# A change to a kernel

A Trainium2 kernel in raw Bass. Each change is traced through the code before it is run; then its result is given, and at the end why.

## The inputs

From the reference program:

~~~python
kernel_name = 'mk_early_fusion_d1_tok_img768_r4_f5ef48'
~~~

The reference program's inputs, by name, type and shape:

~~~text
x: float32 [16, 3, 224, 224]
txt: float32 [16, 128, 192]
L0_tok_W: float32 [192, 768]
L0_tok_b: float32 [192]
L0_tok_class_token: float32 [1, 192]
L0_tok_pos_embed: float32 [197, 192]
L0_attn_W_qkv: float32 [192, 576]
L0_attn_b_qkv: float32 [576]
L0_ffn_Wg: float32 [128, 192]
L0_ffn_e_bias: float32 [128]
L0_ffn_W_gate_up: float32 [128, 192, 928]
L0_ffn_W_down: float32 [128, 464, 192]
L0_ffn_Wsg: float32 [192, 928]
L0_ffn_Wsu: float32 [192, 928]
L0_ffn_Wsd: float32 [928, 192]
~~~

## The kernel

This version passes the check below. Parts that the changes do not touch are left out, as marked.

~~~python
import math
from contextlib import ExitStack
import concourse.bass as bass
from concourse import mybir
F32 = mybir.dt.float32
F32R = mybir.dt.float32r
BF16 = mybir.dt.bfloat16
I32 = mybir.dt.int32
WIDTH_OF = {F32: 4, F32R: 4, I32: 4, BF16: 2}
ALU = mybir.AluOpType
ACT = mybir.ActivationFunctionType
B = 16
# ... lines 13 to 16 left out
DA = 128
DB = D - DA
TXT = 128
IMG = NPATCH + 1
S = IMG + TXT
SP = S + 1
T = B * S
TL = [128, 128, S - 256]
E = 128
K = 6
I = 464
IS = 928
CAP = 192
CH = CAP // 2
F = 116
EM = I // F
FM = IS // 128
LAST = IS - 128 * FM
SM = FM + 1
# ... lines 36 to 38 left out
WIDTH = 384
TILES = WIDTH // 128
AHEAD = ((0, 208, 2), (208, WIDTH, 3), (208 + WIDTH, WIDTH, 3))
BASE = 208 + 2 * WIDTH
ALONE = 1
PACKED = 2
PACKED_BANKS = (0, 6, 5, 0, 6, 5, 1, 0)
PACKED_FREE = (0, 0, 0, 1, 2, 3, 0, 4)
BEHIND = (T - BASE) // WIDTH
AHEAD_TILES = sum(t for _, _, t in AHEAD)
ROWS = T + CAP + WIDTH
TOGETHER = E + 1
MORE = 2 * (E + 1)
AT = 3 * (E + 1)
ADD_TO = AT + E // 2
TABLES = ADD_TO + E // 2
# ... lines 55 to 61 left out
PIECE = 2 * IS // PIECES
SPLIT_AT = (2 + PIECES, 2 + PIECES + FM // 2)
EPS = 1e-5
SCALE = 2.5
ABOVE = 200.0
# ... lines 67 to 72 left out
def wait_apart(eng, passed, *waits):
    for sem, v in waits:
        if not isinstance(v, int) or v > 0:
            eng.wait_ge(sem, v)
            eng.sem_inc(passed, 1)
def by_turns(n):
    return bass.ds((n % 2) * 3, 3)
def build(nc, xp, txt, wtok, wgu, wdn, wsg, wsu, wsd, w_first, c_base, c_late,
          c_cum, c_up, c_ident, c_iota, c_ecol, c_rest, c_rest_col, c_tables, out):
    yw = nc.dram_tensor("yw_rows", (T + CAP, YW), F32, kind="Internal").ap()
    crow = nc.dram_tensor("count_rows", (E, B, SP), BF16, kind="Internal").ap()
    acc = out
    with ExitStack() as ctx:
        def keep(name, shape, dt=F32):
            return ctx.enter_context(nc.sbuf_tensor(name, shape, dt))
        def sem(name):
            return ctx.enter_context(nc.semaphore(name))
        psum = [ctx.enter_context(nc.psum_tensor(f"bank{i}", [128, 512], F32)) for i in range(8)]
        all_hiA = keep("all_hiA", [128, T], F32R)
        all_loA = keep("all_loA", [128, T], F32R)
        all_B = keep("all_B", [128, T], F32R)
# ... lines 94 to 97 left out
        s_hi = keep("s_hi", [128, 2, 2 * IS], F32R)
        s_lo = keep("s_lo", [128, 2, 2 * IS], F32R)
        s_dn = keep("s_dn", [128, FM, 2 * D], F32R)
        s_dl = keep("s_dl", [3 * LAST, D], F32R)
        tables = keep("tables", [1, TABLES], I32)
# ... lines 103 to 111 left out
        sb = Region(start).place
        images = Region(start)
        sb = images.place
# ... lines 115 to 121 left out
        raw_sd = sb("raw_sd", [128, FM, D])
# ... lines 123 to 132 left out
        yT_B = sb("yT_B", [DB + 1, S])
        q_A = sb("q_A", [128, S])
        q_B = sb("q_B", [DB + 1, S])
# ... lines 136 to 163 left out
        for i, y, hiA, loA, st in ((1, y1, y1_hiA, y1_loA, y1_B), (2, y2, y2_hiA, y2_loA, y2_B)):
            norm.append(dict(
# ... lines 166 to 171 left out
                s_hi=sem(f"y{i}T_hi_ready"), s_lo=sem(f"y{i}T_split"), bankA=psum[5 if i == 1 else 3],
# ... lines 173 to 180 left out
        def first_part(at, cols, rows=128):
            return first[0:rows, at:at + cols]
# ... lines 183 to 193 left out
        sb = chunks.place
        s_in_hi = sb("s_in_hi", [128, FM, WIDTH], F32R)
        s_in_lo = sb("s_in_lo", [128, FM, WIDTH], F32R)
        chunks.at = from_addend
# ... lines 198 to 204 left out
        sb = experts.place
# ... lines 206 to 213 left out
        sb = weights_split.place
# ... lines 215 to 217 left out
        sb = lists.place
        active = sb("active", [128, 1])
        rank = sb("rank", [128, 2])
        idle_a = sb("idle_a", [128, 1])
        idle = sb("idle", [128, 1])
        diff = sb("diff", [128, 1])
        place = sb("place", [128, 1])
        pick = sb("pick", [128, E])
        order = sb("order", [1, LIST], I32)
        n_active = sb("n_active", [1, 1], I32)
        counts = [sb(f"counts{p}", [B, SP], BF16) for p in range(2)]
        reach = sb("reach", [B, CAP])
        image = sb("image", [B, CAP], BF16)
        le = sb("le", [CH, S], BF16)
        before = sb("before", [CH, 2])
        tok = sb("tok", [CH, 2])
        past = sb("past", [CH, 2])
        slot_no = sb("slot_no", [CH, 2])
        slot_tok = sb("slot_tok", [CH, LIST, 2], I32)
        get_idx = [sb(f"get_idx{p}", [CH, 2], I32) for p in range(2)]
        put_idx = sb("put_idx", [CH, 2], I32)
# ... lines 239 to 244 stand in the diff
        sc_ps = [psum[6][:, 0:S], psum[7][:, 0:S - 128], psum[7][0:TL[2], S - 128:S - 128 + TL[2]]]
        def turns(n):
            return room[:, bass.ds(n % 2, 1)], room[:, bass.ds((n + 1) % 2, 1)]
        passed = sem("passed")
        w_in = sem("w_in")
        base_in = sem("base_in")
        base_set = sem("base_set")
        first_in = sem("first_in")
        ident_in = sem("ident_in")
        late_in = sem("late_in")
        cum_in = sem("cum_in")
        keep_in = sem("keep_in")
        v_hi_set = sem("v_hi_set")
        m_set = sem("m_set")
        m_hi_set = sem("m_hi_set")
        g_hi_set = sem("g_hi_set")
        qv_lo_set = sem("qv_lo_set")
        late_set = sem("late_set")
        pool_set = sem("pool_set")
        patch_in = sem("patch_in")
        t1_in = sem("t1_in")
# ... lines 266 to 294 left out
        big_out = sem("big_out")
# ... lines 296 to 307 left out
        def up_banks(m, alone):
            if alone == PACKED:
                bank = psum[PACKED_BANKS[m]]
                return bank[:, 0:AHEAD[0][1]], bank[:, AHEAD[0][1]:2 * AHEAD[0][1]]
            return gu_ps if alone and m % 2 else (sg_ps, su_ps)
        def down_bank(t, alone):
            if alone and t % 2:
                return psum[2] if alone == PACKED else dn_ps
# ... lines 316 to 325 left out
        cr_in = [sem(f"cr_in{p}") for p in range(2)]
        reach_ready = sem("reach_ready")
        image_ready = sem("image_ready")
        cnt_mm = sem("cnt_mm")
        le_ready = sem("le_ready")
        tok_ready = sem("tok_ready")
        past_ready = sem("past_ready")
        idx_ready = sem("idx_ready")
        get_idx_ready = sem("get_idx_ready")
        x_in = [sem(f"x_in{p}") for p in range(2)]
        wslot_ready = sem("wslot_ready")
        xT_mm = sem("xT_mm")
        x_hi = sem("x_hi_ready")
        x_split = sem("x_split")
        raw_in = [sem(f"raw_in{p}") for p in range(2)]
        down_in = [sem(f"down_in{p}") for p in range(2)]
        gu_hi_ready = sem("gu_hi_ready")
        gu_split = sem("gu_split")
        gu_mm = sem("gu_mm")
        gate_ready = sem("gate_ready")
        inter_ready = sem("inter_ready")
        dn_mm = sem("dn_mm")
# ... lines 348 to 353 stand in the diff
        s_gate_ready = sem("s_gate_ready")
        s_inter_ready = sem("s_inter_ready")
        s_hi_ready = sem("s_in_hi_ready")
        s_lo_ready = sem("s_in_lo_ready")
        s_half_ready = sem("s_half_ready")
        s_rows_ready = sem("s_rows_ready")
        N_AHEAD = len(AHEAD)
        ADDED_AHEAD = 16 * N_AHEAD
        PER_PAIR = 16 * 5
        def load_order(eng, n):
            return eng.value_load(order[0:1, bass.ds(n, 1)], min_val=0, max_val=E - 1)
        def load_active(eng):
            eng.wait_ge(order_ready, 1)
            return eng.value_load(n_active[0:1, 0:1], min_val=K, max_val=E)
        def load_pairs(eng, n_act):
            return eng.value_load(tables[0:1, bass.ds(n_act, 1)], min_val=K // 2, max_val=E // 2)
        def load_first(eng, n_act):
            return eng.value_load(tables[0:1, bass.ds(n_act + TOGETHER, 1)], min_val=K // 2, max_val=BEHIND - 1)
        def load_more(eng, n_act):
            return eng.value_load(tables[0:1, bass.ds(n_act + MORE, 1)], min_val=0, max_val=E // 2 - BEHIND + 1)
        def arrivals(j, n, p, per):
            return j * per + ((n - p) // 2 + 1) * per
        def tiles_before(o):
            if isinstance(o, int) and o <= N_AHEAD:
                return sum(t for _, _, t in AHEAD[:o])
            return AHEAD_TILES + (o - N_AHEAD) * TILES
        with nc.Block() as block:
            @block.sync
            def _(sp):
                def load(n):
                    wait_apart(sp, passed, (tok_mm, n))
                    sp.dma_start(patches[:, :, 1:IMG], xp[n, :, :, :]).then_inc(patch_in, 16)
                    wait_apart(sp, passed, (h0_ready, n))
                    sp.dma_start(addend[IMG - 128:128, 1, :], txt[n, 0:256 - IMG, :]).then_inc(t1_in, 16)
                    wait_apart(sp, passed, (h0_txt, n))
                    sp.dma_start(txt2[0:TL[2], :], txt[n, 256 - IMG:TXT, :]).then_inc(t2_in, 16)
                def store_residual(n):
                    wait_apart(sp, passed, (h1_ready, n + 1))
                    rows = acc[bass.ds(n * S, S), :]
                    sp.dma_start(rows[0:256, :].rearrange("(t p) c -> p t c", p=128), h1[:, 0:2, :]).then_inc(h1_out, 16)
                    sp.dma_start(rows[256:S, :], h1[0:TL[2], 2, :]).then_inc(h1_out, 16)
                def store_rows(buf, n, cols, out_sem):
                    rows = yw[bass.ds(n * S, S), cols]
                    sp.dma_start(rows[0:256, :].rearrange("(t p) c -> p t c", p=128), buf[:, 0:2, :]).then_inc(out_sem, 16)
                    sp.dma_start(rows[256:S, :], buf[0:TL[2], 2, :]).then_inc(out_sem, 16)
                def store_weights(n):
                    wait_apart(sp, passed, (w_ready, n + 1))
                    store_rows(w_rows, n, slice(D, YW), w_out)
                def store_counts(n):
                    wait_apart(sp, passed, (ct_ready, n + 1))
                    sp.dma_start(crow[:, bass.ds(n, 1), :].rearrange("e o t -> e (o t)"), countT[:, :]).then_inc(ct_out, 16)
                def store_normed(n):
                    wait_apart(sp, passed, (n2["s_y"], n + 1))
                    store_rows(y2, n, slice(0, D), y_out)
                    wait_apart(sp, passed, (n2["s_lo"], n + 1))
                    for big, own in ((all_hiA, n2["hiA"]), (all_loA, n2["loA"]), (all_B, n2["st"])):
                        sp.dma_start(big[:, bass.ds(n * S, S)].bitcast(F32), own[:, 0:S].bitcast(F32)).then_inc(big_out, 16)
# ... lines 411 to 423 left out
                for h in range(2):
                    sp.dma_start(yw[T + h * CH:T + (h + 1) * CH, :], zero[:, :]).then_inc(pad_out, 16)
                    sp.dma_start(acc[T + h * CH:T + (h + 1) * CH, :], zero[:, 0:D]).then_inc(pad_out, 16)
                load(2)
                columns = ((wsg, slice(0, IS), 0), (wsu, slice(IS - LAST, IS), IS), (wsu, slice(0, IS - LAST), UP))
                def load_shared(half, parts=range(3)):
                    for w, part, col in [columns[i] for i in parts]:
                        dst = raw_s[:, col:col + part.stop - part.start]
                        if half == 0:
                            sp.dma_start(dst, w[0:DA, part]).then_inc(s_in, 16)
                        else:
                            sp.dma_start(dst[0:DB, :], w[DA:D, part]).then_inc(s_in, 16)
                            sp.dma_start(dst[DB:128, :], w[DA:D, part]).then_inc(s_in, 16)
                def step(n, shared=None):
                    store_residual(n)
                    if not isinstance(n, int) or n < B - 3:
                        load(n + 3)
                    if not isinstance(n, int) or n > 0:
                        store_counts(n - 1)
                    if shared is not None:
                        load_shared(1, shared)
                    store_normed(n)
                    if not isinstance(n, int) or n > 0:
                        store_weights(n - 1)
                step(0)
                sp.wait_ge(late_set, 2)
                load_shared(0)
                sp.dma_start(raw_sd[:, :, :], wsd[0:128 * FM, :].rearrange("(c p) n -> p c n", p=128)).then_inc(s_down_in, 16)
                for i in range(3):
                    sp.dma_start(raw_sl[i * LAST:(i + 1) * LAST, :], wsd[128 * FM:IS, :]).then_inc(s_down_in, 16)
                with sp.Fori(1, SPLIT_AT[0]) as i:
                    step(i)
                wait_apart(sp, passed, (s_hi_set, PIECES), (s_lo_set, PIECES))
                for i in range(3):
                    step(SPLIT_AT[0] + i, [i])
                with sp.Fori(SPLIT_AT[0] + 3, B - 3) as i:
                    step(i)
                for n in range(B - 3, B - 1):
                    step(n)
                store_residual(B - 1)
                store_counts(B - 2)
# ... lines 465 to 470 stand in the diff
                    e = load_order(sp, 2 * j + n)
                    sp.dma_start(counts[n % 2][:, :], crow[e, :, :]).then_inc(cr_in[n % 2], 16)
                def load_weights(j, n, first=False):
                    if not first:
                        wait_apart(sp, passed, (gu_split, 4 * j + 2 * n - 2))
                    e = load_order(sp, 2 * j + n)
                    raw = raw_gu[n % 2]
                    sp.dma_start(raw[:, 0, :], wgu[e, 0:DA, :]).then_inc(raw_in[n % 2], 16)
                    sp.dma_start(raw[0:DB, 1, :], wgu[e, DA:D, :]).then_inc(raw_in[n % 2], 16)
                    sp.dma_start(raw[DB:128, 1, :], wgu[e, DA:D, :]).then_inc(raw_in[n % 2], 16)
                def load_down(j, n, first=False):
                    if not first:
                        wait_apart(sp, passed, (dn_mm, 2 * j + n - 1))
                    e = load_order(sp, 2 * j + n)
                    sp.dma_start(down_w[n % 2][:, :, :],
                                 wdn[e, :, :].rearrange("(c p) n -> p c n", p=F)).then_inc(down_in[n % 2], 16)
                sp.wait_ge(order_ready, 1)
                sp.wait_ge(ct_out, 16 * B)
                load_counts(0, 0, True)
                load_counts(0, 1, True)
                store_weights(B - 1)
                sp.wait_ge(pv_mm, B)
                load_weights(0, 0, True)
                load_weights(0, 1, True)
                load_down(0, 0, True)
# ... lines 496 to 511 stand in the diff
                pool.tensor_scalar(c["ve"][:, :], c["mv"][:, :, 1], EPS, None, ALU.add)
                pool.tensor_scalar(c["below"][:, :], c["mv"][:, :, 0], -1.0, None, ALU.mult).then_inc(c["s_ve"], 1)
                wait_apart(pool, passed, (c["s_ve"], n + 1), (c["s_y"], n))
                pool.tensor_tensor(c["rstd"][:, :], c["ve"][:, :], half_neg[:, :], ALU.pow).then_inc(c["s_pow"], 1)
                wait_apart(pool, passed, (c["s_pow"], n + 1))
                pool.tensor_tensor(c["shift"][:, :], c["below"][:, :], c["rstd"][:, :], ALU.mult).then_inc(c["s_rstd"], 1)
            @block.gpsimd
            def _(pool):
                pool.memset(patches[:, :, 0:1], 0.0)
                pool.memset(patches[:, :, IMG:], 0.0).then_inc(pool_set, 1)
                pool.memset(half_neg[:, :], -0.5)
                for c in norm:
                    pool.memset(c["mv"][:, :, :], 1.0)
                    for name in ("hiA", "loA", "st"):
                        pool.memset(c[name][:, :].bitcast(F32), 0.0)
                pool.memset(zero, 0.0)
                pool.memset(room[:, :], ABOVE)
                pool.memset(images_full[:, :], 0.0)
                pool.memset(ones[:, :], 1.0)
                pool.memset(choice[:, :, :], LOW)
                pool.memset(w_sum[:, :], 1.0)
                pool.memset(w_inv[:, :], 0.0).then_inc(pool_set, 1)
                pool.wait_ge(pool_set, 2)
                def text_rows(n):
                    wait_apart(pool, passed, (h1_ready, n - 1), (t2_in, 16 * n + 16))
                    pool.tensor_copy(h0[0:TL[2], bass.ds((n % 2) * 3 + 2, 1), :].rearrange("p o c -> p (o c)"),
# ... lines 538 to 548 left out
                with pool.Fori(2, B - 2) as i:
# ... lines 550 to 552 left out
                def get_tokens(j, n, first=False):
# ... lines 554 to 557 left out
                    wait_apart(pool, passed, *waits)
                    pool.tensor_copy(get_idx[p][:, :], slot_tok[:, bass.ds(2 * j + n, 1), :].rearrange("p o h -> p (o h)")
                                     ).then_inc(get_idx_ready, 1)
                    wait_apart(pool, passed, (get_idx_ready, 2 * j + n + 1))
                    for h in range(2):
                        pool.indirect_dma_start(x_rows[p][:, h, :], None, yw[:, :],
                                                bass.IndirectOffsetOnAxis(ap=get_idx[p][:, h:h + 1], axis=0)).then_inc(x_in[p], 16)
                def add_rows(j, n):
                    wait_apart(pool, passed, (added, PER_PAIR * j + 32 * n + ADDED_AHEAD))
                    pool.tensor_copy(put_idx[:, :], slot_tok[:, bass.ds(2 * j + n, 1), :].rearrange("p o h -> p (o h)")
                                     ).then_inc(put_idx_ready, 1)
                    wait_apart(pool, passed, (put_idx_ready, 2 * j + n + 1), (y_ready, 2 * j + n + 2))
                    for h in range(2):
                        pool.indirect_dma_start(acc[:, :], bass.IndirectOffsetOnAxis(ap=put_idx[:, h:h + 1], axis=0),
                                                y_rows[:, h, :], None, compute_op=ALU.add).then_inc(added, 16)
                def add_shared(o, so_far, row, width, tiles):
                    wait_apart(pool, passed, (added, so_far), (s_rows_ready, tiles_before(o) + tiles))
                    r = width // tiles
                    pool.dma_start(acc[bass.ds(row, width), :].rearrange("(t p) n -> p t n", p=r), s_rows[0:r, 0:tiles, :],
# ... lines 577 to 579 left out
                add_shared(0, 0, *AHEAD[0])
# ... lines 581 to 584 left out
                add_shared(1, 16, *AHEAD[1])
                act_n = load_active(pool)
                pairs = load_pairs(pool, act_n)
                get_tokens(0, 2)
                add_shared(2, 32, *AHEAD[2])
                first_k, more_k = load_first(pool, act_n), load_more(pool, act_n)
                with pool.Fori(0, pairs) as j:
# ... lines 592 to 595 left out
                    row = pool.value_load(tables[0:1, bass.ds(j + ADD_TO, 1)], min_val=BASE, max_val=T + CAP)
                    add_shared(j + N_AHEAD, PER_PAIR * j + 64 + ADDED_AHEAD, row, WIDTH, TILES)
                with pool.Fori(first_k, BEHIND) as k:
                    n_before = k + more_k
                    add_shared(n_before + N_AHEAD, n_before * 16 + pairs * 64 + ADDED_AHEAD, k * WIDTH + BASE, WIDTH, TILES)
                wait_apart(pool, passed, (x_in[0], pairs * 32 + 64), (x_in[1], pairs * 32 + 32))
            @block.scalar
            def _(act):
# ... lines 604 to 612 left out
                def turned(n):
# ... lines 614 to 618 left out
                    act.activation(yT_B[0:DB, :], n1["bankB"][0:DB, 0:S], ACT.Copy)
                    act.activation(n1["st"][0:DB, 0:S], n1["bankB"][0:DB, 0:S], ACT.Copy).then_inc(n1["s_hi"], 1)
                def split_hi(n):
                    act.wait_ge(n2["s_T"], n + 1)
                    wait(act, lg_mm, n)
                    wait(act, big_out, 48 * n)
                    act.activation(n2["hiA"][:, 0:S], n2["bankA"][:, 0:S], ACT.Copy)
                    act.activation(n2["st"][0:DB, 0:S], n2["bankB"][0:DB, 0:S], ACT.Copy).then_inc(n2["s_hi"], 1)
# ... lines 627 to 636 left out
                def q_evac(n):
# ... lines 638 to 640 left out
                    act.activation(q_B[:, :], qB_ps[0:DB + 1, 0:S], ACT.Identity,
                                   bias=b_q[0:DB + 1, 1:2]).then_inc(qk_ready, 1)
# ... lines 643 to 679 left out
                def shared_hi(half, i):
                    act.wait_ge(s_in, 48 + 96 * half)
                    cols = bass.ds(i * PIECE, PIECE)
                    act.activation(s_hi[:, half, cols], raw_s[:, cols], ACT.Copy).then_inc(s_hi_set, 1)
                def shared_down_hi(i):
                    act.wait_ge(s_down_in, 64)
                    rows = bass.ds(i * 2, 2)
                    act.activation(s_dn[:, rows, 0:D], raw_sd[:, rows, :], ACT.Copy).then_inc(sd_hi_set, 1)
                def shared_end_hi():
                    act.activation(s_dn[:, FM - 1, 0:D], raw_sd[:, FM - 1, :], ACT.Copy)
# ... lines 690 to 699 left out
                with act.Fori(2, SPLIT_AT[0]) as i:
                    step(i, lambda: shared_hi(0, i - 2))
                with act.Fori(SPLIT_AT[0], SPLIT_AT[1]) as i:
                    step(i, lambda: shared_down_hi(i - SPLIT_AT[0]))
                step(SPLIT_AT[1], shared_end_hi)
                with act.Fori(SPLIT_AT[1] + 1, B - 2) as i:
# ... lines 706 to 710 left out
                def split_x(j, n):
                    act.wait_ge(xT_mm, 2 * j + n + 1)
                    act.activation(x_hiA[:, :], xT_ps[:, 0:CAP], ACT.Copy)
                    act.activation(x_st[0:DB, :], xT_ps[0:DB, CAP:2 * CAP], ACT.Copy).then_inc(x_hi, 1)
# ... lines 715 to 717 left out
                def s_silu(o, width, m, alone=False):
                    act.wait_ge(sg_mm, SM * o + m + 1)
                    if alone == PACKED and m < FM:
                        act.wait_ge(su_mm, FM * o + m + 1)
                    wait(act, s_inter_ready, SM * o + m - 1)
                    r = 128 if m < FM else LAST
                    act.activation(s_gate[m % 2][0:r, 0:width], up_banks(m, alone)[0][0:r, 0:width],
                                   ACT.Silu).then_inc(s_gate_ready, 1)
                def s_hi_part(o, width, m):
# ... lines 727 to 729 left out
                    if m < FM:
# ... lines 731 to 735 left out
                def s_half(o, so_far, width, tiles, t, alone=False):
# ... lines 737 to 740 left out
                    act.activation(s_rows[0:r, t, :], down_bank(t, alone)[0:r, D:2 * D], ACT.Copy).then_inc(s_half_ready, 1)
# ... lines 742 to 749 left out
                _, width, tiles = AHEAD[0]
# ... lines 751 to 760 left out
                s_silu(0, width, 0, PACKED)
                s_silu(0, width, 1, PACKED)
                normed(n2, h1, last)
                s_hi_part(0, width, 0)
                s_silu(0, width, 2, PACKED)
                s_hi_part(0, width, 1)
                split_hi(last)
                s_silu(0, width, 3, PACKED)
                counts(last - 1)
                s_hi_part(0, width, 2)
                s_silu(0, width, 4, PACKED)
                s_hi_part(0, width, 3)
                s_silu(0, width, 5, PACKED)
                sigmoid(last)
                s_hi_part(0, width, 4)
                s_silu(0, width, 6, PACKED)
                s_hi_part(0, width, 5)
                s_silu(0, width, 7, PACKED)
                s_hi_part(0, width, 6)
                s_silu(1, AHEAD[1][1], 0, ALONE)
                counts(last)
                s_hi_part(0, width, 7)
                s_silu(1, AHEAD[1][1], 1, ALONE)
                weights(last - 1)
                s_half(0, 0, width, tiles, 0, PACKED)
                s_half(0, 0, width, tiles, 1, PACKED)
                _, width, tiles = AHEAD[1]
# ... lines 788 to 798 left out
                act.wait_ge(big_out, 48 * B)
                act_n = load_active(act)
# ... lines 801 to 805 left out
                _, width, tiles = AHEAD[2]
# ... lines 807 to 810 left out
                pairs = load_pairs(act, act_n)
# ... lines 812 to 815 left out
                first_k = load_first(act, act_n)
                for t in range(tiles):
                    s_half(2, 32, width, tiles, t, ALONE)
                more_k = load_more(act, act_n)
                def together(j):
                    o = j + N_AHEAD
# ... lines 822 to 854 left out
                with act.Fori(0, pairs) as j:
                    together(j)
                with act.Fori(first_k, BEHIND) as k:
                    n_before = k + more_k
                    s_alone(n_before + N_AHEAD, n_before * 16 + pairs * 64 + ADDED_AHEAD, WIDTH, TILES)
            @block.tensor
            def _(pe):
                def split_product(ps, a, w_hi, w_lo):
                    hiA, loA, st = a
                    passes = ((hiA, w_hi[0]), (hiA, w_lo[0]), (loA, w_hi[0]), (st, w_hi[1]), (st, w_lo[1]))
                    for i, (x, w) in enumerate(passes):
                        mm = pe.matmul(ps, x, w, start=i == 0, stop=i == 4)
# ... lines 867 to 876 left out
                def turn(c, n, counted=None):
# ... lines 878 to 886 left out
                    for t in range(3):
                        r, o = TL[t], t * 128
                        mm = pe.transpose(c["bankB"][0:DB, o:o + r], c["y"][0:r, t, DA:D], ident[0:r, 0:r])
                    mm.then_inc(c["s_T"], 1)
                def query(n):
                    pe.wait_ge(y1_A_split, n + 1)
                    wait(pe, sc_ready, 3 * n)
                    for ps, cols in ((qA_ps, slice(0, 128)), (qB_ps, slice(128, MC))):
                        passes = ((n1["hiA"], qv_hi[:, 0, cols]), (n1["hiA"], qv_lo[:, 0, cols]), (n1["loA"], qv_hi[:, 0, cols]),
                                  (n1["st"], qv_hi[:, 1, cols]), (n1["st"], qv_lo[:, 1, cols]))
                        for i, (x, w) in enumerate(passes):
                            if i == 3 and ps is qA_ps:
                                pe.wait_ge(n1["s_lo"], n + 1)
                            mm = pe.matmul(ps, w, x[:, :], start=i == 0, stop=i == 4)
                        mm.then_inc(qk_mm, 1)
                def value(n):
                    wait(pe, h1_ready, n)
                    for t in range(3):
                        r, o = TL[t], t * 128
                        data = (n1["hiA"][:, o:o + r], n1["loA"][:, o:o + r], n1["st"][:, o:o + r])
                        ps = pv_ps[0:r, t * D:(t + 1) * D] if t < 2 else pv2_ps[0:r, 0:D]
                        mm = split_product(ps, data, [qv_hi[:, h, MC:MC + D] for h in range(2)],
# ... lines 909 to 916 left out
                def attend(n):
                    pe.wait_ge(sc_ready, 3 * n + 3)
                    pe.wait_ge(v_ready, n + 1)
                    for q in range(3):
                        r = TL[q]
                        ps = pv_ps[0:r, q * D:(q + 1) * D] if q < 2 else pv2_ps[0:r, 0:D]
                        for t in range(q + 1):
                            c = SOFF[t] + (q - t) * 128
                            mm = pe.matmul(ps, scores[0:TL[t], c:c + r], v_sb[0:TL[t], t, :], start=t == 0, stop=t == q)
                    mm.then_inc(pv_mm, 1)
                def logits(n):
                    pe.wait_ge(n2["s_lo"], n + 1)
                    for t in range(3):
                        r, o = TL[t], t * 128
                        data = (n2["hiA"][:, o:o + r], n2["loA"][:, o:o + r], n2["st"][:, o:o + r])
                        mm = split_product(lg_ps[0:r, t * E:(t + 1) * E], data, [g_hi[:, h, :] for h in range(2)],
# ... lines 933 to 968 left out
                for i, cols in enumerate((slice(0, 128), slice(128, MC))):
                    for k in range(2):
                        mm = pe.matmul(bias_ps[0:cols.stop - cols.start, i:i + 1], wk_T[k][:, cols], b_row[k],
# ... lines 972 to 985 left out
                with pe.Fori(2, B - 2) as i:
# ... lines 987 to 993 left out
                def turn_rows(j, n):
                    p = n % 2
                    pe.wait_ge(x_in[p], arrivals(j, n, p, 32))
                    for h in range(2):
                        pe.transpose(xT_ps[:, h * CH:(h + 1) * CH], x_rows[p][:, h, 0:DA], ident[0:CH, 0:CH])
                        mm = pe.transpose(xT_ps[0:DB, CAP + h * CH:CAP + (h + 1) * CH], x_rows[p][:, h, DA:D],
                                          ident[0:CH, 0:CH])
                    mm.then_inc(xT_mm, 1)
                def gate_up(j, n, m):
# ... lines 1003 to 1008 left out
                    for half in range(2):
                        cols = slice(half * I + m * F, half * I + (m + 1) * F)
                        ps = gu_ps[m % 2][0:F, half * CAP:(half + 1) * CAP]
                        passes = ((x_hiA, gu_hi[p][:, 0, cols]), (x_hiA, gu_lo[p][:, 0, cols]),
                                  (x_loA, gu_hi[p][:, 0, cols]), (x_st, gu_hi[p][:, 1, cols]),
                                  (x_st, gu_lo[p][:, 1, cols]))
                        for i, (x, w) in enumerate(passes):
                            mm = pe.matmul(ps, w, x[:, :], start=i == 0, stop=i == 4)
                    mm.then_inc(gu_mm, 1)
                def down(j, n, h):
                    if h == 0:
                        if n == 0:
                            pe.wait_ge(s_rows_ready, tiles_before(j + N_AHEAD))
                        pe.wait_ge(y_ready, 2 * j + n + 1)
                        pe.wait_ge(down_in[n % 2], arrivals(j, n, n % 2, 16))
                        pe.wait_ge(inter_ready, 8 * j + 4 * n + 4)
                    rows = slice(h * CH, (h + 1) * CH)
                    for m in range(EM):
                        mm = pe.matmul(dn_ps[0:CH, h * D:(h + 1) * D], inter[:, m, rows], down_w[n % 2][:, m, :],
                                       start=m == 0, stop=m == EM - 1)
                    if h == 1:
                        mm.then_inc(dn_mm, 1)
                def s_up(o, data, width, m, alone=False, free=None):
                    wait_apart(pe, passed, (s_inter_ready, SM * o + m - alone if free is None else free))
                    gate_bank, up_bank = up_banks(m, alone)
                    if m < FM:
# ... lines 1035 to 1040 stand in the diff
                                  (data[2], s_hi[:, 1, cols]), (data[2], s_lo[:, 1, cols]))
                        for i, (x, w) in enumerate(passes):
                            mm = pe.matmul(ps[0:r, 0:width], w, x, start=i == 0, stop=i == 4)
                        mm.then_inc(done, 1)
                def s_down(o, width, tiles, t, alone=False):
                    r = width // tiles
                    rows = slice(t * r, (t + 1) * r)
                    if not alone or t == 0:
                        wait(pe, s_rows_ready, tiles_before(o) + t)
                    elif t > 1:
                        pe.wait_ge(s_rows_ready, tiles_before(o) + t - 1)
                    bank = down_bank(t, alone)
                    for m in range(FM):
                        if t == 0:
                            pe.wait_ge(s_lo_ready, SM * o + m + 1)
                        pe.matmul(bank[0:r, 0:2 * D], s_in_hi[:, m, rows], s_dn[:, m, :], start=m == 0, stop=False)
                        pe.matmul(bank[0:r, 0:D], s_in_lo[:, m, rows], s_dn[:, m, 0:D], start=False, stop=False)
                    if t == 0:
                        pe.wait_ge(s_lo_ready, SM * o + SM)
                    pe.matmul(bank[0:r, 0:D], s_last[:, rows], s_dl[:, :], start=False, stop=True).then_inc(sd_mm, 1)
                def moving(at, width):
                    return [big[:, bass.ds(at, width)] for big in (all_hiA, all_loA, all_B)]
                def s_alone(o, at, width, tiles):
                    data = moving(at, width)
                    for m in range(SM):
                        s_up(o, data, width, m, True)
# ... lines 1067 to 1069 left out
                at, width, tiles = AHEAD[0]
                data = moving(at, width)
# ... lines 1072 to 1074 left out
                pe.wait_ge(big_out, 48 * 4)
                s_up(0, data, width, 0, PACKED, PACKED_FREE[0])
# ... lines 1077 to 1083 left out
                for m in range(1, 4):
                    s_up(0, data, width, m, PACKED, PACKED_FREE[m])
                turn(n2, last, last - 1)
                s_up(0, data, width, 4, PACKED, PACKED_FREE[4])
                pe.wait_ge(h1_ready, B)
                running_counts(last - 1)
                s_up(0, data, width, 5, PACKED, PACKED_FREE[5])
                logits(last)
                pe.wait_ge(ct_ready, last)
                s_up(0, data, width, 6, PACKED, PACKED_FREE[6])
                s_up(0, data, width, 7, PACKED, PACKED_FREE[7])
                data_1 = moving(*AHEAD[1][0:2])
                s_up(1, data_1, AHEAD[1][1], 0, ALONE, 6)
                s_up(1, data_1, AHEAD[1][1], 1, ALONE)
                running_counts(last)
                s_down(0, width, tiles, 0, PACKED)
# ... lines 1100 to 1108 left out
                s_down(0, width, tiles, 1, PACKED)
                _, width, tiles = AHEAD[1]
# ... lines 1111 to 1123 left out
                at, width, tiles = AHEAD[2]
                data = moving(at, width)
                s_up(2, data, width, 0, ALONE)
                act_n = load_active(pe)
                s_up(2, data, width, 1, ALONE)
                turn_rows(0, 0)
                s_up(2, data, width, 2, ALONE)
                pairs = load_pairs(pe, act_n)
                s_up(2, data, width, 3, ALONE)
                count_rows(0, 2, 0)
                s_up(2, data, width, 4, ALONE)
                first_k = load_first(pe, act_n)
                s_up(2, data, width, 5, ALONE)
                count_rows(0, 2, 1)
                s_up(2, data, width, 6, ALONE)
                more_k = load_more(pe, act_n)
                s_up(2, data, width, 7, ALONE)
                for t in range(tiles):
                    s_down(2, width, tiles, t, ALONE)
                pe.wait_ge(big_out, 48 * B)
                def together(j):
                    o = j + N_AHEAD
                    at = pe.value_load(tables[0:1, bass.ds(j + AT, 1)], min_val=BASE, max_val=T - WIDTH)
                    data = moving(at, WIDTH)
                    gate_up(j, 0, 0)
                    s_up(o, data, WIDTH, 0)
                    gate_up(j, 0, 1)
                    s_up(o, data, WIDTH, 1)
                    gate_up(j, 0, 2)
                    s_up(o, data, WIDTH, 2)
                    gate_up(j, 0, 3)
                    s_up(o, data, WIDTH, 3)
                    turn_rows(j, 1)
                    count_rows(j, 3, 0)
                    s_up(o, data, WIDTH, 4)
# ... lines 1159 to 1162 left out
                    s_up(o, data, WIDTH, 5)
                    gate_up(j, 1, 1)
                    s_up(o, data, WIDTH, 6)
                    gate_up(j, 1, 2)
                    s_up(o, data, WIDTH, 7)
# ... lines 1168 to 1176 left out
                with pe.Fori(0, pairs) as j:
                    together(j)
                wait_apart(pe, passed, (y_ready, pairs * 2 + 1))
                with pe.Fori(first_k, BEHIND) as k:
                    s_alone(k + more_k + N_AHEAD, k * WIDTH + BASE, WIDTH, TILES)
            @block.vector
            def _(dve):
                dve.memset(yT_B[DB:DB + 1, :], 1.0)
# ... lines 1185 to 1189 left out
                def stats(c, h, n):
# ... lines 1191 to 1193 left out
                    wait_apart(dve, passed, (c["s_stats"], n + 1))
# ... lines 1195 to 1197 left out
                def split_turned(n):
# ... lines 1199 to 1201 left out
                    dve.wait_ge(n1["s_hi"], n + 1)
                    dve.tensor_tensor(n1["st"][DB:128, 0:S], yT_B[0:DB, :], n1["st"][0:DB, 0:S].bitcast(F32),
                                      ALU.subtract).then_inc(n1["s_lo"], 1)
                def split_lo(n):
                    dve.wait_ge(n2["s_hi"], n + 1)
                    dve.tensor_tensor(n2["loA"][:, 0:S], n2["bankA"][:, 0:S], n2["hiA"][:, 0:S].bitcast(F32), ALU.subtract)
                    dve.tensor_tensor(n2["st"][DB:128, 0:S], n2["bankB"][0:DB, 0:S], n2["st"][0:DB, 0:S].bitcast(F32),
                                      ALU.subtract).then_inc(n2["s_lo"], 1)
                def token_rows(n):
                    dve.wait_ge(tok_mm, n + 1)
                    dve.wait_ge(t1_in, 16 * n + 16)
                    dve.tensor_tensor(h0[:, bass.ds((n % 2) * 3, 2), :], tok_ps[:, 0:2 * D].rearrange("p (t c) -> p t c", t=2),
                                      addend[:, :, :], ALU.add).then_inc(h0_ready, 1)
                    wait_apart(dve, passed, (h0_ready, n + 1), (h0_txt, n + 1))
                    stats(n1, h0[:, by_turns(n), :], n)
                def residual(n):
# ... lines 1218 to 1220 left out
                    dve.tensor_tensor(h1[:, 0:2, :], pv_ps[:, 0:2 * D].rearrange("p (t c) -> p t c", t=2),
                                      h0[:, bass.ds((n % 2) * 3, 2), :], ALU.add)
                    dve.tensor_tensor(h1[0:TL[2], 2, :], pv2_ps[0:TL[2], 0:D],
                                      h0[0:TL[2], bass.ds((n % 2) * 3 + 2, 1), :].rearrange("p o c -> p (o c)"),
# ... lines 1225 to 1244 left out
                def best_of(n):
                    wait_apart(dve, passed, (choice_ready, n + 1))
# ... lines 1247 to 1252 left out
                    wait_apart(dve, passed, (best6_ready, n + 1))
# ... lines 1254 to 1282 left out
                def count_full(n):
                    wait_apart(dve, passed, (ct_ready, n + 1), (full_ready, n))
# ... lines 1285 to 1328 left out
                def shared_lo(half, i):
                    dve.wait_ge(s_hi_set, i + 1 + half * PIECES)
                    cols = bass.ds(i * PIECE, PIECE)
                    dve.tensor_tensor(s_lo[:, half, cols], raw_s[:, cols], s_hi[:, half, cols].bitcast(F32),
                                      ALU.subtract).then_inc(s_lo_set, 1)
                def shared_down_lo(i):
                    dve.wait_ge(sd_hi_set, i + 1)
                    rows = bass.ds(i * 2, 2)
                    dve.tensor_tensor(s_dn[:, rows, D:2 * D], raw_sd[:, rows, :], s_dn[:, rows, 0:D].bitcast(F32),
                                      ALU.subtract)
                def shared_end_lo():
                    dve.wait_ge(sd_hi_set, FM // 2 + 1)
                    dve.tensor_tensor(s_dn[:, FM - 1, D:2 * D], raw_sd[:, FM - 1, :], s_dn[:, FM - 1, 0:D].bitcast(F32),
# ... lines 1342 to 1345 left out
                dve.tensor_copy(tables[:, :], raw_tables).then_inc(tables_set, 1)
# ... lines 1347 to 1350 left out
                with dve.Fori(2, SPLIT_AT[0]) as i:
                    step(i, lambda: shared_lo(0, i - 2))
                with dve.Fori(SPLIT_AT[0], SPLIT_AT[1]) as i:
                    step(i, lambda: shared_down_lo(i - SPLIT_AT[0]))
                step(SPLIT_AT[1], shared_end_lo)
                with dve.Fori(SPLIT_AT[1] + 1, B - 2) as i:
# ... lines 1357 to 1374 left out
                def slot_tokens(j, n):
                    e = load_order(dve, 2 * j + n)
                    wait_apart(dve, passed, (le_ready, 4 * j + 2 * n + 2))
                    dve.tensor_tensor(tok[:, :], before[:, :], tok_base[:, :, bass.ds(e, 1)].rearrange("p h o -> p (h o)"),
                                      ALU.add).then_inc(tok_ready, 1)
                    dve.wait_ge(tok_ready, 2 * j + n + 1)
                    dve.scalar_tensor_tensor(past[:, :], tok[:, :], float(T), slot_no[:, :], ALU.is_ge,
                                             ALU.mult).then_inc(past_ready, 1)
                    dve.wait_ge(past_ready, 2 * j + n + 1)
                    dve.tensor_tensor(slot_tok[:, bass.ds(2 * j + n, 1), :].rearrange("p o h -> p (o h)"), tok[:, :], past[:, :],
                                      ALU.add).then_inc(idx_ready, 1)
                def slot_weights(j, n):
                    p = n % 2
                    e = load_order(dve, 2 * j + n)
                    wait_apart(dve, passed, (x_in[p], arrivals(j, n, p, 32)))
                    dve.tensor_copy(w_slot[p][:, :], x_rows[p][:, :, bass.ds(e + D, 1)].rearrange("p h o -> p (h o)")).then_inc(wslot_ready, 1)
                def split_x(j, n):
                    dve.wait_ge(x_hi, 2 * j + n + 1)
                    dve.tensor_tensor(x_loA[:, :], xT_ps[:, 0:CAP], x_hiA[:, :].bitcast(F32), ALU.subtract)
                    dve.tensor_tensor(x_st[DB:128, :], xT_ps[0:DB, CAP:2 * CAP], x_st[0:DB, :].bitcast(F32),
# ... lines 1395 to 1411 left out
                def s_mul(o, width, m, alone=False):
                    dve.wait_ge(s_gate_ready, SM * o + m + 1)
                    if m < FM:
                        dve.wait_ge(su_mm, FM * o + m + 1)
                    wait(dve, s_lo_ready, SM * o + m - 1)
                    r = 128 if m < FM else LAST
                    gate_bank, up_bank = up_banks(m, alone)
                    up = up_bank[:, 0:width] if m < FM else gate_bank[LAST:2 * LAST, 0:width]
                    dve.tensor_tensor(s_inter[m % 2][0:r, 0:width], s_gate[m % 2][0:r, 0:width], up,
                                      ALU.mult).then_inc(s_inter_ready, 1)
                def s_lo_part(o, width, m):
                    dve.wait_ge(s_hi_ready, SM * o + m + 1)
                    r = 128 if m < FM else LAST
                    hi_part = s_in_hi[:, m, 0:width] if m < FM else s_last[0:LAST, 0:width]
                    lo_part = s_in_lo[:, m, 0:width] if m < FM else s_last[LAST:2 * LAST, 0:width]
                    dve.tensor_tensor(lo_part, s_inter[m % 2][0:r, 0:width], hi_part.bitcast(F32),
                                      ALU.subtract).then_inc(s_lo_ready, 1)
                def s_sum(o, width, tiles, t, alone=False):
                    r = width // tiles
                    dve.wait_ge(s_half_ready, tiles_before(o) + t + 1)
                    dve.tensor_tensor(s_rows[0:r, t, :], down_bank(t, alone)[0:r, 0:D], s_rows[0:r, t, :],
# ... lines 1433 to 1442 left out
                _, width, tiles = AHEAD[0]
# ... lines 1444 to 1457 left out
                s_mul(0, width, 0, PACKED)
                s_mul(0, width, 1, PACKED)
                chosen_of(last - 1)
                s_lo_part(0, width, 0)
                s_mul(0, width, 2, PACKED)
# ... lines 1463 to 1465 left out
                s_mul(0, width, 3, PACKED)
                s_lo_part(0, width, 2)
                s_mul(0, width, 4, PACKED)
                s_lo_part(0, width, 3)
                s_mul(0, width, 5, PACKED)
# ... lines 1471 to 1475 left out
                s_mul(0, width, 6, PACKED)
                s_lo_part(0, width, 5)
                chosen_of(last)
                s_mul(0, width, 7, PACKED)
                s_lo_part(0, width, 6)
                s_mul(1, AHEAD[1][1], 0, ALONE)
# ... lines 1482 to 1484 left out
                s_mul(1, AHEAD[1][1], 1, ALONE)
                s_sum(0, width, tiles, 0, PACKED)
# ... lines 1487 to 1500 left out
                s_sum(0, width, tiles, 1, PACKED)
                _, width, tiles = AHEAD[1]
# ... lines 1503 to 1511 left out
                act_n = load_active(dve)
                s_mul(1, width, 3, ALONE)
                s_lo_part(1, width, 2)
                pairs = load_pairs(dve, act_n)
# ... lines 1516 to 1537 left out
                _, width, tiles = AHEAD[2]
# ... lines 1539 to 1551 left out
                first_k = load_first(dve, act_n)
                for t in range(tiles):
                    s_sum(2, width, tiles, t, ALONE)
                more_k = load_more(dve, act_n)
                def together(j):
                    o = j + N_AHEAD
# ... lines 1558 to 1595 left out
                    s_sum(o, WIDTH, TILES, 1)
                    gu_low(j, 2, 1)
                    slot_weights(j, 2)
                    slots(j, 4, 1)
                    slot_tokens(j, 4)
                    s_sum(o, WIDTH, TILES, 2)
                    weigh(j, 1)
                with dve.Fori(0, pairs) as j:
                    together(j)
                with dve.Fori(first_k, BEHIND) as k:
                    s_alone(k + more_k + N_AHEAD, WIDTH, TILES)
def constants():
    import numpy as np
    i = np.arange(S, dtype=np.float32)
    diff = i[None, :] - i[:, None]
    decay = np.where(diff >= 0, np.float32(0.99) ** np.maximum(diff, 0), 0).astype(np.float32) / np.sqrt(np.float32(D))
    mask = np.zeros((128, SCOLS), np.float32)
    cum = np.zeros((128, 3, SP), np.float32)
    for t in range(3):
        o, r = t * 128, TL[t]
        mask[:r, SOFF[t]:SOFF[t] + S - o] = decay[o:o + r, o:]
        cum[:r, t, 1:] = diff[o:o + r, :] >= 0
# ... lines 1618 to 1624 stand in the diff
        "c_up": (p[:, None] < p[None, :]).astype(np.float32),
        "c_ident": np.eye(128, dtype=np.float32),
        "c_iota": np.tile(np.arange(E, dtype=np.float32), (128, 1)),
        "c_ecol": p[:, None].copy(),
        "c_rest": np.tile(ABOVE - np.arange(CAP, dtype=np.float32), (B, 1)),
        "c_rest_col": ABOVE - np.arange(CAP, dtype=np.float32).reshape(2, CH).T,
        "c_tables": np.concatenate([pairs, together, pairs - together, at, to]).astype(np.float32)[None, :],
    }
def kernel(**inputs):
    import numpy as np
    import concourse.bacc as bacc
    from concourse.bass_utils import run_bass_kernel_spmd
    a = {k: np.asarray(v) for k, v in inputs.items()}
    g, ps = 14, 16
    xp = a["x"].reshape(B, 3, g, ps, g, ps).transpose(0, 1, 3, 5, 2, 4).reshape(B, KC, 128, NPATCH).transpose(0, 2, 1, 3)
    mask, consts = constants()
    wqkv, bqkv = a["L0_attn_W_qkv"], a["L0_attn_b_qkv"]
    wq, wk, wv = wqkv[:, 0:D], wqkv[:, D:2 * D], wqkv[:, 2 * D:]
    bq, bk, bv = bqkv[0:D], bqkv[D:2 * D], bqkv[2 * D:]
    w_first = np.zeros((128, FIRST), np.float32)
    for k in range(2):
        e = slice(k * 96, (k + 1) * 96)
        at = k * QK_COLS
        w_first[0:96, at:at + 128] = wq[0:DA, e].T
        w_first[0:96, at + 128:at + 192] = wq[DA:D, e].T
        w_first[0:96, at + 192:at + 256] = wq[DA:D, e].T
        w_first[0:96, at + 256:at + 256 + D] = wk[:, e].T
        w_first[0:96, at + 256 + D] = bk[e]
        w_first[0:96, at + 256 + MC] = bq[e]
    at = 2 * QK_COLS
    w_first[:, at:at + D] = wv[0:DA]
    w_first[0:DB, at + D:at + 2 * D] = wv[DA:D]
    w_first[DB:128, at + D:at + 2 * D] = wv[DA:D]
    w_first[:, at + 2 * D:] = np.tile(bv, 2)
    c_base = np.zeros((128, 4, D), np.float32)
# ... lines 1660 to 1664 left out
    wg = a["L0_ffn_Wg"].T
    c_late = np.zeros((128, LATE), np.float32)
    c_late[:, 0:SCOLS] = mask
    c_late[:, SCOLS:SCOLS + 2 * E] = np.tile(a["L0_ffn_e_bias"], 2)
    c_late[:, SCOLS + 2 * E:SCOLS + 2 * E + CAP] = ABOVE - np.arange(CAP, dtype=np.float32)
    at = SCOLS + 2 * E + CAP
    c_late[:, at:at + E] = wg[0:DA]
    c_late[0:DB, at + E:] = wg[DA:D]
    c_late[DB:128, at + E:] = wg[DA:D]
    arrays = {
        "xp": xp,
        "txt": a["txt"],
        "wtok": a["L0_tok_W"].T.reshape(KC, 128, D).transpose(1, 0, 2),
# ... lines 1678 to 1687 left out
    arrays = {k: np.ascontiguousarray(v) for k, v in arrays.items()}
# ... lines 1689 to 1693 left out
    return r.results[0]["result"][0:T].reshape(B, S, D)
~~~

## The check

Each version is built for the chip and then run in the instruction-level simulator with its race detector on. The run must end, and the outputs must be finite and agree with the reference within bounds. A version can fail by a data race, a semaphore race, a deadlock, NaN or inf, wrong values, a read of memory that it has not written, or a refusal by the build. The simulator fills memory that was never written with NaN and refuses most reads of bytes that still belong to an earlier tile.

## Change 1, to the kernel above

~~~diff
--- before.py
+++ after.py
@@ -239,6 +239,7 @@
         x_rows = [sb(f"x_rows{p}", [CH, 2, YW]) for p in range(2)]
         w_slot = [sb(f"w_slot{p}", [CH, 2]) for p in range(2)]
         y_rows = sb("y_rows", [CH, 2, D])
+        moving_B = sb("moving_B", [128, WIDTH], F32R)
         tok_ps, pv_ps, pv2_ps, lg_ps, ct_ps = psum[0], psum[1], psum[2], psum[3], psum[4]
         m_ps, bias_ps = (psum[1], psum[2]), psum[3]
         qA_ps, qB_ps = psum[7][:, 0:SP], psum[5][0:MC - 128, 0:SP]
@@ -348,6 +349,7 @@
         y_ready = sem("y_rows_ready")
         put_idx_ready = sem("put_idx_ready")
         added = sem("added")
+        moving_in = sem("moving_in")
         sg_mm = sem("sg_mm")
         su_mm = sem("su_mm")
         sd_mm = sem("sd_mm")
@@ -465,6 +467,12 @@
                 store_normed(B - 1)
                 store_counts(B - 1)
                 store_weights(B - 2)
+                def load_moving(at, chunks_done):
+                    wait_apart(sp, passed, (su_mm, FM * chunks_done))
+                    sp.dma_start(moving_B[DB:128, :].bitcast(F32),
+                                 all_B[0:DB, bass.ds(at, WIDTH)].bitcast(F32)).then_inc(moving_in, 16)
+                sp.wait_ge(big_out, 48 * B)
+                load_moving(AHEAD[1][0], 1)
                 def load_counts(j, n, first=False):
                     if not first:
                         wait_apart(sp, passed, (cnt_mm, 4 * j + 2 * n - 2))
@@ -496,16 +504,27 @@
                 load_down(0, 1, True)
                 act_n = load_active(sp)
                 pairs = load_pairs(sp, act_n)
+                load_moving(AHEAD[2][0], 2)
                 load_counts(0, 2)
                 load_counts(0, 3)
+                first_k, more_k = load_first(sp, act_n), load_more(sp, act_n)
+                load_moving(BASE, 3)
+                def next_moving(i, chunks_done):
+                    at = sp.value_load(tables[0:1, bass.ds(i + AT, 1)], min_val=BASE, max_val=T - WIDTH)
+                    load_moving(at, chunks_done)
                 with sp.Fori(0, pairs) as j:
                     for p in range(2):
                         load_counts(j, p + 4)
                         load_weights(j, p + 2)
                         load_down(j, p + 2)
+                        if p == 0:
+                            next_moving(j + 1, j + N_AHEAD + 1)
+                with sp.Fori(first_k, BEHIND) as k:
+                    next_moving(k + 1, k + more_k + N_AHEAD + 1)
                 wait_apart(sp, passed, *[(x, pairs * m + a) for x, m, a in (
                     (raw_in[0], 48, 48), (raw_in[1], 48, 48), (down_in[0], 16, 16), (down_in[1], 16, 16),
                     (cr_in[0], 16, 32), (cr_in[1], 16, 32))])
+                wait_apart(sp, passed, (moving_in, pairs * 16 + 16 * (N_AHEAD + 1)))
                 wait_apart(sp, passed, (added, pairs * (PER_PAIR - 16) + ADDED_AHEAD + 16 * BEHIND))
             def rstd_pool(pool, c, n):
                 wait_apart(pool, passed, (c["s_mv"], n + 1))
@@ -1035,6 +1054,19 @@
                         products = ((m * 128, 128, gate_bank, sg_mm), (UP + m * 128, 128, up_bank, su_mm))
                     else:
                         products = ((m * 128, 2 * LAST, gate_bank, sg_mm),)
+                    if m < FM and alone != PACKED:
+                        for col, r, ps, done in products:
+                            cols = slice(col, col + r)
+                            passes = ((data[0], s_hi[:, 0, cols]), (data[0], s_lo[:, 0, cols]), (data[1], s_hi[:, 0, cols]),
+                                      (data[2], s_hi[:, 1, cols]))
+                            for i, (x, w) in enumerate(passes):
+                                pe.matmul(ps[:, 0:width], w, x, start=i == 0, stop=False)
+                        if m == 0:
+                            wait_apart(pe, passed, (moving_in, 16 * o))
+                        for part, x, (col, r, ps, done) in ((slice(0, DB), data[2][0:DB, :], products[0]),
+                                                            (slice(DB, 128), moving_B[DB:128, :], products[1])):
+                            pe.matmul(ps[:, 0:width], s_lo[part, 1, col:col + r], x, start=False, stop=True).then_inc(done, 1)
+                        return
                     for col, r, ps, done in products:
                         cols = slice(col, col + r)
                         passes = ((data[0], s_hi[:, 0, cols]), (data[0], s_lo[:, 0, cols]), (data[1], s_hi[:, 0, cols]),
@@ -1618,7 +1650,7 @@
     p = np.arange(128, dtype=np.float32)
     pairs = (np.arange(E + 1) + 1) // 2
     together = np.minimum(pairs, BEHIND - 1)
-    at = np.minimum(np.arange(E // 2), BEHIND - 2) * WIDTH + BASE
+    at = np.minimum(np.arange(E // 2), BEHIND - 1) * WIDTH + BASE
     to = np.where(np.arange(E // 2) < BEHIND - 1, at, T + CAP)
     return mask, {
         "c_cum": cum,
~~~

### Trace

Step 1. The diff, hunk by hunk.
- 239: new SBUF tile `moving_B`, [128, 384] F32R, 1536 bytes per partition, placed in `lists`.
- 348: new semaphore `moving_in`.
- 465: SP gains `load_moving`, a wait on `big_out`, and the first load, for chunk 1. They come after `store_weights(B - 2)`.
- 496: SP loads for chunks 2 and 3, reads `first_k` and `more_k`, adds `next_moving` in the pair loop and in a new `Fori(first_k, BEHIND)`, and adds a final wait on `moving_in`.
- 1035: in `s_up` with `m < FM` and `alone != PACKED`, four passes go to both banks, then a wait on `moving_in` at m == 0, then two 64-row products with `s_lo`. The increments of `sg_mm` and `su_mm` now sit on those products.
- 1618: the table `at` saturates at BEHIND - 1 in place of BEHIND - 2.

Step 2. Constants. DA = 128 and DB = 64, so D = 192. S = 197 + 128 = 325 with 196 patches, T = 5200 and BASE = 976. BEHIND = 4224 / 384 = 11, FM = 7, LAST = 32, SM = 8, N_AHEAD = 3. AHEAD[1] is (208, 384, 3).

Step 3. Arithmetic of the new products. The old fifth pass used `data[2]` over 128 partitions with `s_lo[:, 1, ...]`. `all_B` holds the high part in 0:64 and the low part in 64:128. `load_shared` puts the same weight rows in both halves of `raw_s`, so `s_lo[0:64, 1]` and `s_lo[64:128, 1]` agree. The gate product takes high × low from partitions 0:64. The up product takes the copied high rows at 64:128 with `s_lo` at 64:128. Only low × low is dropped. The operands of each product start at the same partition, 0 or 64, which are legal row tile positions.

Step 4. Do the two row tiles collide in PSUM? They may run concurrently, and the Trainium skill's PSUM page says that different row tiles must not access one bank at the same time. Width 384 in fp32 is 1536 bytes, so gate and up cannot both fit in one 2 KiB bank. For odd m with ALONE they are the two entries of `gu_ps`, also 384 columns each. The banks differ, and `start=True` in one cannot clear the bits of the other.

Step 5. Is `moving_B` overwritten while it is read? `load_moving(at, chunks_done)` waits for `su_mm` at FM * chunks_done. The up product reads `moving_B` and increments `su_mm` itself, so 7, 14 and 21 mean that chunks 0, 0..1 and 0..2 have finished with it. In the loop, j = 0 waits for 28 and then loads chunk 4. PE waits for 16 * o with exactly o loads issued before that point, and the next load needs chunk o complete, so the value 16 * o cannot be made up from a later DMA. The buffer protocol by itself is sound.

Step 6. Addresses. Pair trip j loads table entry j + 1 for chunk j + 4. The last trip loads entry `pairs` for the first lone chunk, k = first_k = min(pairs, 10). With the new saturation, entry 10 is 4816 = T - WIDTH, which matches k * 384 + 976 at k = 10. For k = 10 entry 11 is 4816 as well, and its load is only drained. With pairs = 64, entry AT + 64 is ADD_TO + 0, whose value is 976 and not 4816. Chunk 67 would then take the wrong rows for a small correction term. Whether pairs reaches 64 depends on the inputs, which are not shown, and the effect is of low-part size. This stays a side risk.

Step 7. Queue order around the first load. SP runs, in order:
- `store_normed(B - 1)`
- `store_counts(B - 1)`
- `store_weights(B - 2)`
- `sp.wait_ge(big_out, 48 * B)`
- `load_moving(AHEAD[1][0], 1)`

`store_counts(n)` begins with `wait_apart(sp, passed, (ct_ready, n + 1))`, so `store_counts(B - 1)` holds SP until `ct_ready` is 16. No DMA for `moving_in` is issued before that. Who brings `ct_ready` to 16?

Step 8. The tail of PE, in order:
- `running_counts(last - 1)`
- s_up(0) for 5, then `logits(last)`
- `pe.wait_ge(ct_ready, last)`
- s_up(0) for 6 and 7
- `s_up(1, data_1, AHEAD[1][1], 0, ALONE, 6)`
- `s_up(1, data_1, AHEAD[1][1], 1, ALONE)`
- `running_counts(last)`

With last = 15, the wait for `ct_ready` at 15 stands after the counts of image 14. One count per image therefore raises the semaphore by one, and the 16th needs `running_counts(last)`. The body of that function is left out. The wait for `last` and the `n + 1` waits in `store_counts` and `count_full` fix the numbering.

Step 9. The new wait in that first `s_up(1, ...)`. Here alone is ALONE and not PACKED, and m = 0 < FM, so the new branch runs. After eight matmuls it executes `wait_apart(pe, passed, (moving_in, 16 * o))` with o = 1, that is `moving_in >= 16`. PE stops there, ahead of `running_counts(last)`.

Step 10. Could ACT raise `ct_ready` without PE? ACT runs `s_silu(1, AHEAD[1][1], 0, ALONE)` before `counts(last)`. That silu waits for `sg_mm >= 8 * 1 + 0 + 1 = 9`. The ninth increment now hangs on the gate's last product, which stands behind the `moving_in` wait. ACT is therefore stuck before `counts(last)` as well, so two separate paths hold back the 16th `ct_ready`.

Step 11. Is there any other source of `moving_in`? The only increment is `.then_inc(moving_in, 16)` inside `load_moving`, and its first call is the one on SP in step 7. The cycle is:
- SP in `store_counts(15)` waits for `ct_ready` 16.
- That needs `running_counts(last)` on PE and `counts(last)` on ACT.
- Both stand behind `moving_in` 16.
- SP issues that load only after `store_counts(15)`.

Before the change `s_up(1, ...)` waited only on `s_inter_ready`, 6 for m = 0, so the cycle did not exist.

Step 12. Can an earlier failure come first? At this point `moving_B` has never been written by DMA, so its possible overlay with image-phase buffers is never exercised. The layout lines of `lists` and the total SBUF use are left out. The growth is 1.5 KiB, and the printed lines show no overflow. The address question of step 6 lies far beyond the stall.

Step 13. Weighing. The cycle is fixed by program order on SP, PE and ACT, so it holds on every schedule and comes before the first use of `moving_B`. The table entry at pairs = 64 ranks second and is input dependent. The forecast is a hang near the end of the image phase, with SP, PE and ACT waiting on one another.

Verdict before the run: it deadlocks (chance of passing: 4 in 100).

### Result

The version deadlocked.

~~~text
DeadlockException: Deadlock detected!
simulate(): machine quiescent with 5 timeline(s) still parked — deadlock:
  Core 0: ACT waits for PE, PE waits for SP, SP waits for ACT.
  The program has branches, so an instruction said to be still to come may never run.
  Core 0: ACT is stuck at I-2117 (EventSemaphore, just before kernel.py:743): sg_mm (Sem212) is 8 and must be >= 9. PE I-3152 (Matmult, kernel.py:1068) would add 1, but comes 1 instruction after I-3151, where PE is stuck; 31 more instructions would add to it.
  Core 0: PE is stuck at I-3151 (EventSemaphore, just before kernel.py:1068): moving_in (Sem211) is 0 and must be >= 16. SP I-583 (DMACopy, kernel.py:472) would add 16, but comes 6 instructions after I-574, where SP is stuck; 4 more instructions would add to it.
  Core 0: SP is stuck at I-574 (EventSemaphore, just before kernel.py:406): ct_ready (Sem162) is 15 and must be >= 16. ACT I-2124 (Activation, kernel.py:681) would add 1, but comes 4 instructions after I-2117, where ACT is stuck.
  Core 0: DVE is stuck at I-5121 (EventSemaphore, just before kernel.py:1452): s_gate_ready (Sem215) is 8 and must be >= 9. ACT I-2118 (Activation, kernel.py:743) would add 1, but comes 1 instruction after I-2117, where ACT is stuck; 31 more instructions would add to it.
  Core 0: PL is stuck at I-1214 (EventSemaphore, just before kernel.py:595): s_rows_ready (Sem220) is 0 and must be >= 2. DVE I-5137 (TensorTensor, kernel.py:1464) would add 1, but comes 10 instructions after I-5121, where DVE is stuck; 13 more instructions would add to it.
~~~

## Trying a fix

Step 11 found this cycle: SP's `ct_ready` stays 15, PE's `moving_in` 0 and ACT's `sg_mm` 8. The first load must precede `store_counts(B - 1)`, yet follow `store_normed(B - 1)`, which feeds chunk 0. Step 6's `AT + 64` overrun also needs a 65th `at` entry.

~~~diff
--- before.py
+++ after.py
@@ -51,5 +51,5 @@
 MORE = 2 * (E + 1)
 AT = 3 * (E + 1)
-ADD_TO = AT + E // 2
+ADD_TO = AT + E // 2 + 1
 TABLES = ADD_TO + E // 2
 SOFF = [0, S, S + (S - 128)]
@@ -466,6 +466,4 @@
                 store_counts(B - 2)
                 store_normed(B - 1)
-                store_counts(B - 1)
-                store_weights(B - 2)
                 def load_moving(at, chunks_done):
                     wait_apart(sp, passed, (su_mm, FM * chunks_done))
@@ -474,4 +472,6 @@
                 sp.wait_ge(big_out, 48 * B)
                 load_moving(AHEAD[1][0], 1)
+                store_counts(B - 1)
+                store_weights(B - 2)
                 def load_counts(j, n, first=False):
                     if not first:
@@ -1651,6 +1651,6 @@
     pairs = (np.arange(E + 1) + 1) // 2
     together = np.minimum(pairs, BEHIND - 1)
-    at = np.minimum(np.arange(E // 2), BEHIND - 1) * WIDTH + BASE
-    to = np.where(np.arange(E // 2) < BEHIND - 1, at, T + CAP)
+    at = np.minimum(np.arange(E // 2 + 1), BEHIND - 1) * WIDTH + BASE
+    to = np.where(np.arange(E // 2) < BEHIND - 1, at[0:E // 2], T + CAP)
     return mask, {
         "c_cum": cum,
~~~

SP then waits only for its issued copies and for `su_mm` 7, which PE reaches before `moving_in`, so the cycle opens. Later loads wait for finished chunks. The 65th entry makes the last pair trip's load right at 64 pairs. The main risk is `moving_B`: the left-out region layout may overlay it on image buffers still in use. A left-out table size is a smaller risk. Chance of passing: 60 in 100.

The patched version passed the check.

The run confirms that the cycle is gone; the patched version was not run on a chip. It cures the fault. "which feeds chunk 0" is false: chunk 0 reads rows 0:208, and `store_normed(B - 1)` has to precede the first load only because of the kept `big_out` wait of 48 * B. The 65th entry was not tested alone.

## Why change 1 failed

The rule comes from the code and the message: each engine's waits hold its later instructions, and this cycle has no outside source for `moving_in`. Before the change the first `s_up(1, ...)` waited only on `s_inter_ready`, which needs nothing that SP does after `store_counts(B - 1)`.

A chip would hang too (not run), since the Trainium skill's page on debugging hangs lists unsatisfiable semaphore waits as a cause.

The trace in hindsight. The forecast was right. Steps 7 to 11 decided it, and the message confirms them. Step 8 inferred the `ct_ready` count from printed waits because the body of `running_counts` is left out; the message settles the count and ACT's part. Step 4's "The banks differ" rests on the left-out definitions of `gu_ps`, `sg_ps` and `su_ps`. Step 6's side risk, entry AT + 64 holding 976, is removed in the patched version by the 65th `at` entry. No run shows whether the inputs reach that entry. Step 6's "its load is only drained" holds only for 10 pairs or more. With fewer, SP issues 14 loads in all, while its final wait on `moving_in` counts only `pairs` + 4 of them; the patch leaves this as it is.

To carry over. When a new DMA feeds an engine through a new wait, list every wait ahead of that DMA on its issuing queue and check that none needs work that the waiting engine, or one fed by it, does after the new wait.
